# A change to a kernel

A Trainium2 kernel in Tile for eight cores. Each change is traced through the code before it is run; then its result is given, and at the end why.

## The inputs

From the reference program:

~~~python
kernel_name = 'mk_conv_attn_hybrid_d2_conv_nhwc768_r4_7e7bc7'
~~~

The reference program's inputs, by name, type and shape, before any split over the cores:

~~~text
x: bfloat16 [8, 32, 32, 192]
L0_conv_qkv_w: bfloat16 [192, 576]
L0_conv_qkv_b: bfloat16 [576]
L0_conv_proj_w: bfloat16 [192, 192]
L0_conv_proj_b: bfloat16 [192]
L0_conv_rel_pos_h: bfloat16 [63, 16]
L0_conv_rel_pos_w: bfloat16 [63, 16]
L1_attn_Wq: bfloat16 [192, 192]
L1_attn_bq: bfloat16 [192]
L1_attn_Wk: bfloat16 [192, 192]
L1_attn_bk: bfloat16 [192]
L1_attn_Wv: bfloat16 [192, 192]
L1_attn_bv: bfloat16 [192]
L1_ffn_W1: bfloat16 [16, 192, 192]
L1_ffn_b1: bfloat16 [16, 192]
L1_ffn_W2: bfloat16 [16, 192, 192]
L1_ffn_b2: bfloat16 [16, 192]
L1_ffn_Wg: bfloat16 [16, 192]
L1_ffn_bg: bfloat16 [16]
~~~

## The kernel

This version passes the check below. Parts that the changes do not touch are left out, as marked.

~~~python
import ml_dtypes
import numpy as np
from contextlib import ExitStack
import concourse.bass as bass
from concourse import mybir
from concourse.kernels.custom_comms.mesh import tile_mesh_allgather_device
BF = mybir.dt.bfloat16
F32 = mybir.dt.float32
U32 = mybir.dt.uint32
ACTF = mybir.ActivationFunctionType
OP = mybir.AluOpType
def input_shard_spec():
    return {"x": (("core_a", "core_b", "hbm"), None, None, None)}
def consts_np():
# ... lines 15 to 17 left out
    for kt in range(8):
# ... lines 19 to 28 left out
    ea = np.zeros((63, 8, 4, 2, 16))
    for tt in range(8):
# ... lines 31 to 36 left out
    eb = np.zeros((63, 32, 32))
    for qh in range(32):
        for kh in range(32):
            eb[qh - kh + 31, qh, kh] = 1.0
    c["eb"] = eb.reshape(63, 1024)
    sel = np.zeros((16, 16, 128))
    for e in range(16):
        sel[e, e, :] = 1.0
    c["sel"] = sel.reshape(16, 16 * 128)
    ch = np.arange(192)
# ... lines 47 to 53 stand in the diff
    cnp, gmat = consts_np()
    x = ins["x"]
    out = outs[0]
    with ExitStack() as es:
        cp = es.enter_context(tc.sbuf_pool(name="const", bufs=1))
        big = es.enter_context(tc.sbuf_pool(name="big", bufs=1))
        wk = es.enter_context(tc.sbuf_pool(name="work", bufs=2))
        pp = es.enter_context(tc.sbuf_pool(name="pp", bufs=5))
        scp = es.enter_context(tc.psum_pool(name="scp", bufs=1))
        up = es.enter_context(tc.psum_pool(name="up", bufs=1))
        mp = es.enter_context(tc.psum_pool(name="mp", bufs=1))
        dp = es.enter_context(tc.tile_pool(name="dp", bufs=1, space=bass.MemoryType.DRAM))
        def sb(name, shape, dt=BF, tag=None):
            return big.tile(shape, dt, name=name, tag=tag or name)
        def m32(name="m"):
# ... lines 69 to 74 stand in the diff
            arr = cnp[name].astype(ml_dtypes.bfloat16)
            d = nc.inline_tensor(arr, name="c_" + name)
            t = cp.tile(shape, BF, name="k_" + name)
            return d, t
        ident_d, ident = const("ident", [128, 128])
        SY.dma_start(out=ident[:], in_=ident_d[:])
        SY.dma_start(out=xsb[:, 0:4, :], in_=xv[:, 0:4, :])
        S.dma_start(out=xsb[:, 4:8, :], in_=xv[:, 4:8, :])
        relw = sb("relw", [63, 4, 32])
        relh = sb("relh", [63, 4, 32])
        V.memset(relw[:].rearrange("p a b -> p (a b)").bitcast(U32), 0)
        V.memset(relh[:].rearrange("p a b -> p (a b)").bitcast(U32), 0)
        S.dma_start(out=relw[:, :, 0:16], in_=ins["L0_conv_rel_pos_w"][:, :].unsqueeze(1).to_broadcast([63, 4, 16]))
        S.dma_start(out=relh[:, :, 0:16], in_=ins["L0_conv_rel_pos_h"][:, :].unsqueeze(1).to_broadcast([63, 4, 16]))
        eab = sb("eab", [63, 2048], tag="hx")
        ea, eb = eab[:, 0:1024], eab[:, 1024:2048]
# ... lines 91 to 94 left out
        SY.dma_start(out=w1A[:], in_=ins["L0_conv_qkv_w"][0:128, :])
        SY.dma_start(out=w1B[0:64, :], in_=ins["L0_conv_qkv_w"][128:192, :])
        SY.dma_start(out=w1B[64:65, :], in_=ins["L0_conv_qkv_b"][:].unsqueeze(0))
# ... lines 98 to 100 left out
        SY.dma_start(out=gmA[:], in_=gm_d[0:128, :])
        SY.dma_start(out=gmB[:], in_=gm_d[128:192, :])
        oha_d, oha = const("oha", [128, 1024])
        SY.dma_start(out=oha[:], in_=oha_d[:])
        ohb_d, ohb = const("ohb", [128, 128])
        SY.dma_start(out=ohb[:], in_=ohb_d[:])
# ... lines 107 to 111 left out
        ZZ = sb("ZZ", [128, 12288], tag="Z")
        ZA = ZZ[:, 0:8192].rearrange("p (a b c d e) -> p a b c d e", a=8, b=4, c=2, d=4)
        ZB = ZZ[:, 8192:12288].rearrange("p (a b c) -> p a b c", a=32, b=4)
# ... lines 115 to 135 left out
        KV = sb("KV", [128, 6144], tag="X1")
        Va1 = KV[:, 0:3072].rearrange("p (a b c) -> p a b c", a=8, b=12)
# ... lines 138 to 141 left out
        G.memset(oTB[64:65, :], 1.0)
        Va2 = sb("Va2", [128, 8, 12, 32])
        G.memset(Va2[:], 1.0)
        ones1 = cp.tile([1, 128], BF, name="ones1")
        G.memset(ones1[:], 1.0)
        px = scp.tile([128, 2048], F32, tag="sc4", name="px")
        xTA = px[:, 0:512].bitcast(BF)
        xTB = px[:, 512:1024].bitcast(BF)
        for tt in range(8):
# ... lines 151 to 156 stand in the diff
        for h in range(2):
            V.bn_stats(stA[:, h, :], xTA[:, h * 512:h * 512 + 512])
        mvA = wk.tile([128, 2], F32, tag="gmv", name="mvA")
        V.bn_aggr(mvA[:], stA[:])
        for h in range(2):
            V.bn_stats(stB[0:64, h, :], xTB[0:64, h * 512:h * 512 + 512])
        mvB = wk.tile([128, 2], F32, tag="gmv", name="mvB")
        V.bn_aggr(mvB[0:64, :], stB[0:64])
        V.tensor_copy(gs[0:64, 2:3], mvB[0:64, 0:1])
        V.scalar_tensor_tensor(gs[0:64, 3:4], mvB[0:64, 0:1], mvB[0:64, 0:1], mvB[0:64, 1:2], OP.mult, OP.add)
# ... lines 167 to 172 left out
        T.matmul(gps[0:64, 4:6], lhsT=gmB[:, 128:192], rhs=gs[0:64, 2:4], start=False, stop=True)
        def norm_coef(n, ps, nm):
            g = wk.tile([128, 2], F32, tag="ngg", name="ngg" + nm)
            V.tensor_copy(g[0:n, :], ps)
            var = wk.tile([128, 1], F32, tag="ngv", name="ngv" + nm)
            V.scalar_tensor_tensor(var[0:n, :], g[0:n, 0:1], g[0:n, 0:1], g[0:n, 1:2], OP.mult, OP.subtract)
            lv = wk.tile([128, 1], F32, tag="ngl", name="ngl" + nm)
            S.activation(lv[0:n, :], var[0:n, :], ACTF.Ln, scale=-1.0, bias=eps5[0:n, :])
            rs = wk.tile([128, 1], F32, tag="ngr", name="ngr" + nm)
            S.activation(rs[0:n, :], lv[0:n, :], ACTF.Exp, scale=-0.5)
# ... lines 183 to 208 stand in the diff
            c = slice(h * 512, h * 512 + 512)
            V.tensor_scalar(xnA[:, c], xTA[:, c], rsA[:], nbA[:], OP.mult, OP.add)
            S.activation(xnB[0:64, c], xTB[0:64, c], ACTF.Identity, scale=rsB[0:64, :], bias=nbB[0:64, :])
        Qa = [[sb("Qa%d%d" % (a, b), [128, 3, 512], tag="Q%d%d" % (a, b)) for b in range(2)] for a in range(2)]
        RW = sb("RW", [128, 3, 1024])
        def proj_T(dst_ps, w, g, sA_, sB_, blk):
            c = slice(blk * 512, blk * 512 + 512)
            T.matmul(dst_ps, lhsT=w[0][:, g].rearrange("p j c -> p (j c)"), rhs=sA_[:, c], start=True, stop=False)
            T.matmul(dst_ps, lhsT=w[1][:, g].rearrange("p j c -> p (j c)"), rhs=sB_[:, c], start=False, stop=True)
        def k1(g, blk):
            ps = m32("k1ps")
# ... lines 220 to 222 left out
        def q1_parts(g, blk, first=False):
            st = {}
            c = slice(blk * 512, blk * 512 + 512)
            ev = S.copy if first else V.tensor_copy
            def p0():
                ps = m32("q1ps")
                proj_T(ps[:], wq, g, xnA, xnB, blk)
                st["q"] = wk.tile([128, 512], BF, tag="qT", name="qT")
# ... lines 231 to 241 left out
            def pb():
# ... lines 243 to 248 left out
                ev(RW[:, g, c], rb[:])
            return [p0, pb, lambda: pa(0), lambda: pa(1)]
        def vproj(dst, sA_, sB_, wvA, wvB, t0):
            ps = m32("vps")
            for u in range(2):
                c = slice((t0 + u) * 128, (t0 + u) * 128 + 128)
                o = ps[:, u * 192:u * 192 + 192]
                T.matmul(o, lhsT=sA_[:, c], rhs=wvA, start=True, stop=False)
                T.matmul(o, lhsT=sB_[:, c], rhs=wvB, start=False, stop=True)
            V.tensor_copy(dst[:, t0:t0 + 2, :, 0:16], ps[:, 0:384].rearrange("p (t h c) -> p t h c", t=2, h=12))
# ... lines 259 to 276 stand in the diff
                if len(self.units) == self.size:
                    self.flush()
            def flush(self):
# ... lines 280 to 308 stand in the diff
            def tick(self):
                self.credit += self.rate
                while self.q and self.credit >= 1.0:
                    if isinstance(self.q[0], tuple):
                        if self.q[0] not in done:
                            return
                        self.q.pop(0)
                        continue
                    self.q.pop(0)()
                    self.credit -= 1.0
# ... lines 319 to 375 stand in the diff
            n = len(tts)
            mv = wk.tile([128, 4, 2], F32, tag="lmv", name="lmv")
            for i, tt in enumerate(tts):
                st = wk.tile([128, 6], F32, tag="lst", name="lst")
                V.bn_stats(st[:], t[:, tt, :])
                V.bn_aggr(mv[:, i, :], st[:])
            ve = wk.tile([128, 4], F32, tag="lve", name="lve")
            V.tensor_scalar(ve[:, 0:n], mv[:, 0:n, 1], 1e-5, None, OP.add)
            rs = wk.tile([128, 4], F32, tag="lrs", name="lrs")
            G.tensor_tensor(rs[:, 0:n], ve[:, 0:n], mhalf[:, 0:n], OP.pow)
            nb = wk.tile([128, 4], F32, tag="lnb", name="lnb")
            V.scalar_tensor_tensor(nb[:, 0:n], mv[:, 0:n, 0], -1.0, rs[:, 0:n], OP.mult, OP.mult)
            for i, tt in enumerate(tts):
                V.tensor_scalar(dst(i), t[:, tt, :], rs[:, i:i + 1], nb[:, i:i + 1], OP.mult, OP.add)
        def to_T(src, dA, dB, co, nt):
            tp = m16("ttp")
# ... lines 392 to 399 left out
        W = {}
        tn = {}
        def post1_parts(blk, O):
            st = {}
            off, n = blocks1[blk]
            nt = n // 128
            t0 = off // 128
            def proj(tp):
                ps = m32("pjp")
                for u in range(2):
                    tl = tp * 2 + u
                    c = slice(tl * 128, tl * 128 + 128)
                    o = ps[:, u * 192:u * 192 + 192]
                    T.matmul(o, lhsT=oTA[:, c], rhs=W["pw"][0][:], start=True, stop=False)
                    T.matmul(o, lhsT=oTB[:, c], rhs=W["pw"][1][:], start=False, stop=True)
                tt = t0 + tp * 2
                V.tensor_tensor(t1[:, tt:tt + 2, :].rearrange("p a b -> p (a b)"), ps[:, 0:384],
                                xsb[:, tt:tt + 2, :].rearrange("p a b -> p (a b)"), OP.add)
            def ln():
                st["tn"] = wk.tile([128, 4, 192], BF, tag="tn", name="tn")
                layernorm(t1, [t0 + i for i in range(nt)], lambda i: st["tn"][:, i, :])
            def fin():
                if blk == 0:
                    tn["A"] = sb("tnA", [128, 1024], tag="xnA")
                    tn["B"] = sb("tnB", [65, 1024], tag="xnB")
                    G.memset(tn["B"][64:65, :], 1.0)
                to_T(lambda tl: st["tn"][:, tl, :], tn["A"], tn["B"], off, nt)
            return ([lambda: to_T(lambda tl: O[:, tl, :], oTA, oTB, 0, nt)] + [lambda tp=tp: proj(tp) for tp in range(nt // 2)]
                    + [ln, fin])
        Q2, K2 = {}, {}
        def qk2_parts(blk):
            off, n = blocks1[blk]
            half = off // 512
            def one(g, which):
                if half not in Q2:
                    Q2[half] = sb("Q2_%d" % half, [128, 3, 512], tag="Q0%d" % half)
                    K2[half] = sb("K2_%d" % half, [128, 3, 512], tag="Q1%d" % half)
                w, d = (W["k2"], K2) if which == "k" else (W["q2"], Q2)
                ps = m32("qk2")
                c = slice(off, off + n)
                T.matmul(ps[:, 0:n], lhsT=w[0][:, g].rearrange("p j c -> p (j c)"), rhs=tn["A"][:, c], start=True, stop=False)
                T.matmul(ps[:, 0:n], lhsT=w[1][:, g].rearrange("p j c -> p (j c)"), rhs=tn["B"][:, c], start=False, stop=True)
                V.tensor_copy(d[half][:, g, off % 512:off % 512 + n], ps[:, 0:n])
            r = []
            for g in range(3):
                r.append(lambda g=g: one(g, "k"))
                r.append(lambda g=g: one(g, "q"))
                if g == 0:
                    for tp in range(n // 256):
                        r.append(lambda tp=tp: vproj(Va2, tn["A"], tn["B"], W["v2"][0][:], W["v2"][1][:], off // 128 + tp * 2))
            return r
        blocks1 = {0: (0, 512), 1: (512, 256), 2: (768, 256)}
        def scores1(units):
# ... lines 453 to 459 stand in the diff
                        kt = kts[i]
                        r = slice(32 * j, 32 * j + 32)
                        oo = o[:, i * n:(i + 1) * n]
                        if pas == 0:
                            T.matmul(oo, lhsT=Ka[r, g, kt * 128:kt * 128 + 128],
                                     rhs=Qa[kt // 4][off // 512][r, g, off % 512:off % 512 + n], start=True, stop=False)
# ... lines 466 to 473 stand in the diff
        def wload(name, wap, bap):
            a = sb(name + "A", [128, 192])
            b = sb(name + "B", [65, 192])
            SY.dma_start(out=a[:], in_=wap[0:128, :])
            SY.dma_start(out=b[0:64, :], in_=wap[128:192, :])
            SY.dma_start(out=b[64:65, :], in_=bap[:].unsqueeze(0))
            return a, b
        def load_w(n):
            ab = sb(n + "s", [128, 24, 192], tag="X2")
            a, b = ab[:, 0:16, :], ab[:, 16:24, :]
            SY.dma_start(out=a, in_=ins[n][:, 0:128, :].rearrange("e h d -> h e d"))
            for hf in range(2):
                SY.dma_start(out=b[64 * hf:64 * hf + 64, :, :], in_=ins[n][8 * hf:8 * hf + 8, 128:192, :].rearrange("e h d -> h e d"))
            return a, b
        def loads2():
            W["pw"] = wload("pw", ins["L0_conv_proj_w"], ins["L0_conv_proj_b"])
            W["q2s"] = wload("q2", ins["L1_attn_Wq"], ins["L1_attn_bq"])
            W["k2s"] = wload("k2", ins["L1_attn_Wk"], ins["L1_attn_bk"])
            W["v2"] = wload("v2", ins["L1_attn_Wv"], ins["L1_attn_bv"])
            W["wg"] = sb("wgs", [16, 192])
            SY.dma_start(out=W["wg"][:], in_=ins["L1_ffn_Wg"][:, :])
# ... lines 495 to 498 left out
            W["bg"] = sb("bgs", [1, 16])
            SY.dma_start(out=W["bg"][:], in_=ins["L1_ffn_bg"][:].unsqueeze(0))
            io_d = nc.inline_tensor(np.tile(np.arange(16, dtype=np.float32), (128, 1)), name="c_iota")
            W["iota"] = cp.tile([128, 16], F32, name="iota16")
# ... lines 503 to 508 left out
        W1p = sb("W1p", [128, 24, 192])
        W2p = sb("W2p", [128, 24, 192])
        def wt_parts(key, name, dst):
# ... lines 512 to 515 left out
            def pA(i0):
                ps = m16("wtp")
# ... lines 518 to 521 left out
            def pB(i0):
                ps = m16("wtp")
# ... lines 524 to 529 left out
        wgA = sb("wgA", [128, 16])
        wgB = sb("wgB", [128, 16])
        def wg_trans():
            ps = m16("wgp")
            T.transpose(ps[:, 0:16], W["wg"][:, 0:128], ident[0:16, 0:16])
            T.transpose(ps[:, 16:32], W["wg"][:, 64:192], ident[0:16, 0:16])
            V.tensor_copy(wgA[:], ps[:, 0:16])
            V.tensor_copy(wgB[:], ps[:, 16:32])
        wvA, wvB = w1A[:, 384:576], w1B[:, 384:576]
        vp = [lambda t0=t0: vproj(Va1, xnA, xnB, wvA, wvB, t0) for t0 in (0, 2, 4, 6)]
        wt1 = wt_parts("1s", "L1_ffn_W1", W1p)
        wt2 = wt_parts("2s", "L1_ffn_W2", W2p)
        prep = {
# ... lines 543 to 552 stand in the diff
        for blk in range(3):
            n = blocks1[blk][1]
            m = 512 // n
            for g in range(3):
# ... lines 557 to 572 stand in the diff
                    kt = kts[i]
                    r = slice(32 * j, 32 * j + 32)
                    k4 = (kt % 4) * 128
# ... lines 576 to 583 stand in the diff
        hx = sb("hx", [128, 8, 256], tag="hx")
# ... lines 585 to 689 stand in the diff
        def gather(t0, t1_):
            c = slice(t0 * 192, t1_ * 192)
            tile_mesh_allgather_device(tc, every[:, :, c], res[:, t0:t1_, :].rearrange("p t c -> p (t c)"), "R p f -> S p R f",
                                       replica_groups=GROUP)
            SY.dma_start(out=ov[:, :, c], in_=every[:, :, c])
        def merge(*ls):
            r = []
            n = max(len(l) for l in ls)
            for i in range(n):
                for l in ls:
                    if i < len(l):
                        r.append(l[i])
            return r
        def banks(blk, g, kts):
            off, n = blocks2[blk]
# ... lines 705 to 741 stand in the diff
~~~

## The check

Each version is built for the chip and then run in the instruction-level simulator with its race detector on. The run must end, and the outputs must be finite and agree with the reference within bounds. A version can fail by a data race, a semaphore race, a deadlock, NaN or inf, wrong values, a read of memory that it has not written, or a refusal by the build. The simulator fills memory that was never written with NaN and refuses most reads of bytes that still belong to an earlier tile. Tile gives a tile its slot at its first write; tiles of one tag take their slots in the order in which the code first writes them, while other ready work may be reordered; a deadlock over slots is found when the kernel is built.

## Change 1, to the kernel above

~~~diff
--- before.py
+++ after.py
@@ -47,7 +47,6 @@
     gm = (ch[:, None] // 6 == ch[None, :] // 6) / 6.0
     return c, gm
 GROUP = [list(range(8))]
-PRIO = 120
 def kernel(tc, ins, outs):
     nc = tc.nc
     V, S, G, T, SY = nc.vector, nc.scalar, nc.gpsimd, nc.tensor, nc.sync
@@ -69,6 +68,7 @@
             return mp.tile([128, 512], F32, tag="m", name=name)
         def m16(name="mb"):
             return mp.tile([128, 1024], BF, tag="m", name=name)
+        es.enter_context(tc.manual_schedule(engines={mybir.EngineType.PE}))
         xsb = sb("xsb", [128, 8, 192])
         xv = x[0].rearrange("h w c -> (h w) c").rearrange("(p t) c -> p t c", p=128)
         def const(name, shape):
@@ -151,6 +151,26 @@
             T.transpose(xTA[:, tt * 128:(tt + 1) * 128], xsb[:, tt, 0:128], ident[:])
         for tt in range(8):
             T.transpose(xTB[0:64, tt * 128:(tt + 1) * 128], xsb[:, tt, 128:192], ident[:])
+        def fill_rel():
+            zc = sb("zc", [128, 2048], tag="X2")
+            mh = scp.tile([128, 1024], F32, tag="sc2", name="mh")
+            mz = px[:, 1024:2048]
+            for h in range(2):
+                T.matmul(mh[:, h * 512:h * 512 + 512], lhsT=relh[:].rearrange("p a b -> p (a b)"), rhs=eb[:, h * 512:h * 512 + 512], start=True, stop=True)
+            for h in range(2):
+                T.matmul(mz[:, h * 512:h * 512 + 512], lhsT=relw[:].rearrange("p a b -> p (a b)"), rhs=ea[:, h * 512:h * 512 + 512], start=True, stop=True)
+            S.copy(zc[:, 1024:2048], mh[:])
+            S.copy(zc[:, 0:1024], mz)
+            za = ZA.rearrange("p a b c d e -> p (a b c) d e")
+            for j in range(4):
+                r = slice(32 * j, 32 * j + 32)
+                eng = (S.copy if j % 2 else V.tensor_copy)
+                eng(ZB[r, :, j, :], zc[r, 1024:2048].rearrange("p (a m) -> p a m", m=32))
+            for j in range(4):
+                r = slice(32 * j, 32 * j + 32)
+                eng = (S.copy if j % 2 else V.tensor_copy)
+                eng(za[r, :, j, 16:32], zc[r, 0:1024].rearrange("p (a m) -> p a m", m=16))
+        fill_rel()
         stA = wk.tile([128, 2, 6], F32, tag="gst", name="gstA")
         stB = wk.tile([128, 2, 6], F32, tag="gst", name="gstB")
         gs = wk.tile([128, 4], F32, tag="gs", name="gs")
@@ -183,26 +203,6 @@
             nb = wk.tile([128, 1], F32, tag="ngb", name="ngb" + nm)
             V.scalar_tensor_tensor(nb[0:n, :], g[0:n, 0:1], -1.0, rs[0:n, :], OP.mult, OP.mult)
             return rs, nb
-        def fill_rel():
-            zc = sb("zc", [128, 2048], tag="X2")
-            mh = scp.tile([128, 1024], F32, tag="sc2", name="mh")
-            mz = px[:, 1024:2048]
-            for h in range(2):
-                T.matmul(mh[:, h * 512:h * 512 + 512], lhsT=relh[:].rearrange("p a b -> p (a b)"), rhs=eb[:, h * 512:h * 512 + 512], start=True, stop=True)
-            for h in range(2):
-                T.matmul(mz[:, h * 512:h * 512 + 512], lhsT=relw[:].rearrange("p a b -> p (a b)"), rhs=ea[:, h * 512:h * 512 + 512], start=True, stop=True)
-            S.copy(zc[:, 1024:2048], mh[:])
-            S.copy(zc[:, 0:1024], mz)
-            za = ZA.rearrange("p a b c d e -> p (a b c) d e")
-            for j in range(4):
-                r = slice(32 * j, 32 * j + 32)
-                eng = (S.copy if j % 2 else V.tensor_copy)
-                eng(ZB[r, :, j, :], zc[r, 1024:2048].rearrange("p (a m) -> p a m", m=32))
-            for j in range(4):
-                r = slice(32 * j, 32 * j + 32)
-                eng = (S.copy if j % 2 else V.tensor_copy)
-                eng(za[r, :, j, 16:32], zc[r, 0:1024].rearrange("p (a m) -> p a m", m=16))
-        fill_rel()
         rsA, nbA = norm_coef(128, gps[:, 0:2], "A")
         rsB, nbB = norm_coef(64, gps[0:64, 4:6], "B")
         for h in range(2):
@@ -259,18 +259,25 @@
         U_all = {}
         done = set()
         class Stream:
-            def __init__(self, scores, scale, av):
-                self.scores, self.scale, self.av = scores, scale, av
+            def __init__(self):
+                self.kind = {}
                 self.cur = None
                 self.size = 4
+                self.sizes = 6
                 self.hist = []
                 self.ready = []
-                self.hook = None
+                self.hold = None
+            def start(self, size, sizes, hold=None):
+                self.flush()
+                self.size, self.sizes, self.hold = size, sizes, hold
             def bank(self, u):
                 if self.cur is None:
                     w = self.size
-                    self.cur = scp.tile([128, w * 512], F32, tag="sc%d" % w, name="sct")
-                    self.pt = pp.tile([128, w * 512], BF, tag="P%d" % w, name="P")
+                    if w == 3:
+                        self.cur = self.hold[:, 0:1536]
+                    else:
+                        self.cur = scp.tile([128, w * 512], F32, tag="sc%d" % w, name="sct")
+                    self.pt = pp.tile([128, w * 512], BF, tag="P%d" % max(w, 2) if w != 3 else "P4", name="P")
                     self.units = []
                 b = len(self.units)
                 self.units.append((u, self.cur[:, b * 512:b * 512 + 512], self.pt[:, b * 512:b * 512 + 512]))
@@ -280,29 +287,37 @@
                 if self.cur is None:
                     return
                 w = len(self.units) * 512
-                with tc.high_priority(offset=PRIO):
-                    self.scores(self.units)
-                    S.activation(self.pt[:, 0:w], self.cur[:, 0:w], ACTF.Exp, scale=self.scale)
+                scores, scale, _ = self.kind[self.units[0][0][4]]
+                scores(self.units)
+                S.activation(self.pt[:, 0:w], self.cur[:, 0:w], ACTF.Exp, scale=scale)
                 self.hist.append(self.units)
                 self.cur = None
-                self.size = 6 - self.size
+                self.size = self.sizes - self.size
+                bgd.run_urgent()
                 self.emit_av(2)
-                if self.hook:
-                    self.hook()
+                bgd.tick()
             def emit_av(self, keep):
                 while len(self.hist) > keep:
                     self.ready += self.hist.pop(0)
                 while len(self.ready) >= 4 or (keep == 0 and self.ready):
-                    self.av(self.ready[:4])
-                    self.ready = self.ready[4:]
+                    k = self.ready[0][0][4]
+                    b = [u for u in self.ready[:4] if u[0][4] == k]
+                    self.kind[k][2](b)
+                    self.ready = self.ready[len(b):]
             def drain(self):
                 self.flush()
                 self.emit_av(0)
+                bgd.run_urgent()
         class Background:
             def __init__(self):
                 self.q = []
                 self.credit = 0.0
                 self.rate = 0.0
+                self.urgent = []
+            def run_urgent(self):
+                u, self.urgent = self.urgent, []
+                for f in u:
+                    f()
             def add(self, fns, n):
                 self.q += list(fns)
                 self.rate = len(self.q) / float(max(n, 1))
@@ -319,57 +334,61 @@
                 if not self.q:
                     self.credit = 0.0
             def flush(self):
+                self.run_urgent()
                 while self.q:
                     f = self.q.pop(0)
                     if not isinstance(f, tuple):
                         f()
         bgd = Background()
         rcall = sb("rcall", [128, 192], F32)
-        def norm_o(g, n, U, O, rc):
+        def norm_o(g, n, U, O, rc, key):
             nt = n // 128
             ub = wk.tile([128, 512], BF, tag="ub", name="ub")
             V.tensor_copy(ub[:, 0:n], U[:, 0:n])
-            tp = m16("utp")
-            for tl in range(nt):
-                T.transpose(tp[:, tl * 128:(tl + 1) * 128], ub[:, tl * 128:(tl + 1) * 128], ident[:])
-            tv = tp[:, 0:n].rearrange("p (t j c) -> p t j c", t=nt, j=4)
-            r4 = rc.rearrange("p (t j o) -> p t j o", t=nt, j=4)
-            V.reciprocal(r4, tv[:, :, :, 16:17])
-            V.tensor_tensor(O[:, 0:nt, g * 64:(g + 1) * 64].rearrange("p t (j c) -> p t j c", j=4),
-                            tv[:, :, :, 0:16], r4.to_broadcast([128, nt, 4, 16]), OP.mult)
-        def make_av(Va, blocks, Os, rc0):
+            def rest():
+                tp = m16("utp")
+                for tl in range(nt):
+                    T.transpose(tp[:, tl * 128:(tl + 1) * 128], ub[:, tl * 128:(tl + 1) * 128], ident[:])
+                tv = tp[:, 0:n].rearrange("p (t j c) -> p t j c", t=nt, j=4)
+                r4 = rc.rearrange("p (t j o) -> p t j o", t=nt, j=4)
+                V.reciprocal(r4, tv[:, :, :, 16:17])
+                V.tensor_tensor(O[:, 0:nt, g * 64:(g + 1) * 64].rearrange("p t (j c) -> p t j c", j=4),
+                                tv[:, :, :, 0:16], r4.to_broadcast([128, nt, 4, 16]), OP.mult)
+                done.add(key)
+            bgd.urgent.append(rest)
+        FIRST = [(0, 0), (0, 1), (0, 2), (1, 0)]
+        def make_av(kind, Va, blocks, Os, rc0):
+            U = {}
+            st = {"k": 0}
             def av(units):
                 for i in range(max(len(u[0][2]) for u in units)):
                     for (u, _, p) in units:
-                        g, j, kts, blk = u
+                        g, j, kts, blk, _k = u
                         off, n = blocks[blk]
                         key = (blk, g)
                         if i >= len(kts):
                             continue
-                        if key not in U_all:
-                            if n <= 256:
-                                if "U2" not in U_all:
-                                    U_all["U2"] = up.tile([128, 512], F32, tag="u", name="U2")
-                                    U_all["k"] = 0
-                                h = U_all["k"] % 2
-                                U_all["k"] += 1
-                                U_all[key] = [U_all["U2"][:, h * 256:h * 256 + 256], 0]
+                        shared = kind == 2 and key in FIRST
+                        if key not in U:
+                            if kind == 2:
+                                if "t" not in st:
+                                    st["t"] = up.tile([128, 512], F32, tag="u", name="U2")
+                                h = st["k"] % 4
+                                st["k"] += 1
+                                U[key] = [st["t"][:, h * 128:h * 128 + 128], 0]
                             else:
-                                U_all[key] = [up.tile([128, 512], F32, tag="u", name="U"), 0]
-                        ent = U_all[key]
+                                U[key] = [up.tile([128, 512], F32, tag="u", name="U"), 0]
+                        ent = U[key]
                         kt = kts[i]
                         T.matmul(ent[0][32 * j:32 * j + 32, 0:n], lhsT=Va[:, kt, 4 * g + j, :], rhs=p[:, i * n:(i + 1) * n],
-                                 start=(kt == 0 and not (Va is Va2 and key == (0, 1))), stop=(kt == 7 and not (Va is Va2 and key == (0, 0))))
+                                 start=(kt == 0 and (not shared or key == FIRST[0])), stop=(kt == 7 and (not shared or key == FIRST[-1])))
                         ent[1] += 1
-                        if ent[1] == 32:
-                            if Va is Va2 and key == (0, 0):
-                                continue
-                            for k2 in ([(0, 0), key] if Va is Va2 and key == (0, 1) else [key]):
-                                gg = k2[1]
-                                c = rc0 + (off // 128) * 12 + gg * 4 * (n // 128)
-                                norm_o(gg, n, U_all[k2][0], Os[blk], rcall[:, c:c + 4 * (n // 128)])
-                                del U_all[k2]
-                                done.add((rc0, blk, gg))
+                        if ent[1] == 32 and (not shared or key == FIRST[-1]):
+                            for k2 in (FIRST if shared else [key]):
+                                b2, gg = k2
+                                c = rc0 + (blocks[b2][0] // 128) * 12 + gg * 4 * (n // 128)
+                                norm_o(gg, n, U[k2][0], Os[b2], rcall[:, c:c + 4 * (n // 128)], (kind, b2, gg))
+                                del U[k2]
             return av
         t1 = sb("t1", [128, 8, 192], F32)
         def layernorm(t, tts, dst):
@@ -453,7 +472,7 @@
             for i in range(max(len(u[0][2]) for u in units)):
                 for pas in range(2):
                     for (u, o, _) in units:
-                        g, j, kts, blk = u
+                        g, j, kts, blk, _k = u
                         off, n = blocks1[blk]
                         if i >= len(kts):
                             continue
@@ -466,8 +485,8 @@
                         else:
                             T.matmul(oo, lhsT=ohb[r, :], rhs=RW[r, g, off:off + n], start=False, stop=True)
         O1 = {b: sb("O1_%d" % b, [128, n // 128, 192]) for b, (_, n) in blocks1.items()}
-        s1 = Stream(scores1, 1.0, make_av(Va1, blocks1, O1, 0))
-        s1.hook = bgd.tick
+        sm = Stream()
+        sm.kind[1] = (scores1, 1.0, make_av(1, Va1, blocks1, O1, 0))
         k1(0, 0)
         for f in q1_parts(0, 0, True):
             f()
@@ -543,10 +562,10 @@
             (0, 0): vp[0:1] + [lambda: k1(0, 1)] + vp[1:] + [lambda: k1(1, 0)] + q1_parts(1, 0) + [lambda: k1(1, 1)],
             (0, 1): [lambda: k1(2, 0)] + q1_parts(2, 0) + [lambda: k1(2, 1)],
             (0, 2): q1_parts(0, 1) + q1_parts(1, 1),
-            (1, 0): q1_parts(2, 1) + [(0, 0, 2)],
+            (1, 0): q1_parts(2, 1) + [(1, 0, 2)],
             (1, 1): post1_parts(0, O1[0]),
             (1, 2): qk2_parts(0),
-            (2, 0): [(0, 1, 2)] + post1_parts(1, O1[1]),
+            (2, 0): [(1, 1, 2)] + post1_parts(1, O1[1]),
             (2, 1): qk2_parts(1),
             (2, 2): [],
         }
@@ -557,16 +576,13 @@
                 bgd.add(prep[(blk, g)], 9 if blk == 0 else 5)
                 for k0 in range(0, 8, m):
                     for j in range(4):
-                        s1.bank((g, j, list(range(k0, k0 + m)), blk))
-        s1.drain()
-        bgd.flush()
-        for f in post1_parts(2, O1[2]) + qk2_parts(2) + [wg_trans]:
-            f()
-        blocks2 = {0: (0, 256), 1: (256, 256), 2: (512, 256), 3: (768, 128), 4: (896, 128)}
+                        sm.bank((g, j, list(range(k0, k0 + m)), blk, 1))
+        nop = lambda: None
+        blocks2 = {b: (128 * b, 128) for b in range(8)}
         def scores2(units):
             for i in range(max(len(u[0][2]) for u in units)):
                 for (u, o, _) in units:
-                    g, j, kts, blk = u
+                    g, j, kts, blk, _k = u
                     off, n = blocks2[blk]
                     if i >= len(kts):
                         continue
@@ -576,8 +592,11 @@
                     T.matmul(o[:, i * n:(i + 1) * n], lhsT=K2[kt // 4][r, g, k4:k4 + 128],
                              rhs=Q2[off // 512][r, g, off % 512:off % 512 + n], start=True, stop=True)
         O2 = {b: sb("O2_%d" % b, [128, n // 128, 192]) for b, (_, n) in blocks2.items()}
-        s2 = Stream(scores2, float(1.0 / np.sqrt(192.0)), make_av(Va2, blocks2, O2, 96))
-        s2.hook = bgd.tick
+        sm.kind[2] = (scores2, float(1.0 / np.sqrt(192.0)), make_av(2, Va2, blocks2, O2, 96))
+        sm.flush()
+        hold = scp.tile([128, 2048], F32, tag="sc4", name="hold")
+        sm.start(3, 5, hold)
+        moe_ps = hold[:, 1536:2048]
         res = sb("res", [128, 8, 192], tag="res")
         every = sb("every", [128, 8, 1536], tag="Z")
         hpre = sb("hpre", [128, 8, 192])
@@ -585,105 +604,102 @@
         W["sel"] = sb("sel", [16, 16, 128], tag="RW")
         sel_d = nc.inline_tensor(cnp["sel"].astype(ml_dtypes.bfloat16), name="c_sel")
         SY.dma_start(out=W["sel"][:].rearrange("a b c -> a (b c)"), in_=sel_d[:])
-        def ffn(b, last=False):
-            off, n = blocks2[b]
-            nt = n // 128
-            t0 = off // 128
-            tts = list(range(t0, t0 + nt))
+        xslot = {}
+        def ffn(tt, last=False):
             st = {}
-            def trans3(src, ev):
+            def trans3(src):
                 tp = m16("t3")
-                for i in range(nt):
-                    for s, c0 in enumerate((0, 128, 64)):
-                        T.transpose(tp[:, s * n + i * 128:s * n + (i + 1) * 128], src(i)[:, c0:c0 + 128], ident[:])
-                Sx = wk.tile([128, 3, 256], BF, tag="Sx", name="Sx")
-                ev(Sx[:, :, 0:n], tp[:, 0:3 * n].rearrange("p (s t) -> p s t", s=3))
+                for s, c0 in enumerate((0, 128, 64)):
+                    T.transpose(tp[:, s * 128:(s + 1) * 128], src[:, c0:c0 + 128], ident[:])
+                Sx = wk.tile([128, 3, 128], BF, tag="Sx", name="Sx")
+                V.tensor_copy(Sx[:].rearrange("p a b -> p (a b)"), tp[:, 0:384])
                 return Sx
             def mask_mult(tg):
                 Sx, M = st["S"], st["M"]
-                mT = sb("mT", [128, 8, 3, 256], tag=tg)
-                Mv = M[:, :, 0:n].rearrange("p (m two) t -> p m two t", two=2)
-                def mul(eng, r, s, par):
+                mT = sb("mT", [128, 8, 3, 128], tag=tg)
+                Mv = M[:].rearrange("p (m two) t -> p m two t", two=2)
+                def mul(r, s, par):
                     k = r.stop - r.start
-                    eng.tensor_tensor(mT[r, :, s, 0:n], Sx[r, s, 0:n].unsqueeze(1).to_broadcast([k, 8, n]), Mv[r, :, par, :], OP.mult)
-                mul(V, slice(0, 64), 1, 0)
-                mul(V, slice(64, 128), 1, 1)
-                mul(V, slice(0, 128), 0, 0)
-                mul(V, slice(0, 128), 2, 1)
+                    V.tensor_tensor(mT[r, :, s, :], Sx[r, s, :].unsqueeze(1).to_broadcast([k, 8, 128]), Mv[r, :, par, :], OP.mult)
+                mul(slice(0, 128), 0, 0)
+                mul(slice(0, 64), 1, 0)
+                mul(slice(64, 128), 1, 1)
+                mul(slice(0, 128), 2, 1)
                 st["mT"] = mT
-            def moe(i, Wp, bs):
-                ps = m32("moe")
+            def moe(k0, k1_, Wp, bs):
                 mT = st["mT"]
-                for k in range(24):
-                    T.matmul(ps[:, 0:192], lhsT=mT[:, k // 3, k % 3, i * 128:(i + 1) * 128], rhs=Wp[:, k, :], start=(k == 0), stop=False)
-                T.matmul(ps[:, 0:192], lhsT=st["maskT"][:, i * 128:(i + 1) * 128], rhs=bs[:], start=False, stop=True)
-                return ps
+                o = moe_ps[:, 0:192]
+                for k in range(k0, k1_):
+                    T.matmul(o, lhsT=mT[:, k // 3, k % 3, :], rhs=Wp[:, k, :], start=(k == 0), stop=False)
+                if k1_ == 24:
+                    T.matmul(o, lhsT=st["maskT"][:], rhs=bs[:], start=False, stop=True)
             def load_M():
-                M = wk.tile([128, 16, 256], BF, tag="M", name="M", bufs=2)
+                M = wk.tile([128, 16, 128], BF, tag="M", name="M", bufs=3)
                 d = st["md"]
                 ts = d.tensor if hasattr(d, "tensor") else d
-                SY.dma_start(out=M[:, :, 0:n], in_=bass.AP(ts, d.offset, [[0, 128], [n, 16], [1, n]]))
+                SY.dma_start(out=M[:], in_=bass.AP(ts, d.offset, [[0, 128], [128, 16], [1, 128]]))
                 st["M"] = M
-            def a0():
-                V.tensor_tensor(t1[:, t0:t0 + nt, :], t1[:, t0:t0 + nt, :], O2[b][:], OP.add)
-                tx = wk.tile([128, 2, 256], BF, tag="tnx", name="tnx")
-                layernorm(t1, tts, lambda i: tx[:, i, 0:192])
-                V.tensor_copy(tx[:, 0:nt, 192:256], tx[:, 0:nt, 0:64])
-                st["S"] = trans3(lambda i: tx[:, i, :], V.tensor_copy)
-            def a1():
+            def a0d():
+                V.tensor_tensor(t1[:, tt, :], t1[:, tt, :], O2[tt][:, 0, :], OP.add)
+                tx = wk.tile([128, 256], BF, tag="tnx", name="tnx")
+                layernorm(t1, [tt], lambda i: tx[:, 0:192])
+                V.tensor_copy(tx[:, 192:256], tx[:, 0:64])
+                st["tx"] = tx
+            def a0p():
+                st["S"] = trans3(st["tx"])
+            def a1a():
                 Sx = st["S"]
                 lp = m32("lg")
-                for i in range(nt):
-                    c = slice(i * 128, i * 128 + 128)
-                    o = lp[:, i * 16:i * 16 + 16]
-                    T.matmul(o, lhsT=Sx[:, 0, c], rhs=wgA[:], start=True, stop=False)
-                    T.matmul(o, lhsT=Sx[64:128, 2, c], rhs=wgB[64:128, :], start=False, stop=False)
-                    T.matmul(o, lhsT=ones1[:], rhs=W["bg"][:], start=False, stop=True)
-                lg = wk.tile([128, 2, 16], F32, tag="lgs", name="lgs")
-                V.tensor_copy(lg[:, 0:nt, :].rearrange("p a b -> p (a b)"), lp[:, 0:16 * nt])
-                mk = wk.tile([128, 2, 16], BF, tag="mk", name="mk")
-                for i in range(nt):
-                    mx = wk.tile([128, 8], F32, tag="mx", name="mx")
-                    ix = wk.tile([128, 8], U32, tag="ix", name="ix")
-                    V.max_with_indices(mx[:], ix[:], lg[:, i, :])
-                    xf = wk.tile([128, 1], F32, tag="xf", name="xf")
-                    V.tensor_copy(xf[:], ix[:, 0:1])
-                    V.tensor_scalar(mk[:, i, :], W["iota"][:], xf[:], None, OP.is_equal)
+                o = lp[:, 0:16]
+                T.matmul(o, lhsT=Sx[:, 0, :], rhs=wgA[:], start=True, stop=False)
+                T.matmul(o, lhsT=Sx[64:128, 2, :], rhs=wgB[64:128, :], start=False, stop=False)
+                T.matmul(o, lhsT=ones1[:], rhs=W["bg"][:], start=False, stop=True)
+                lg = wk.tile([128, 16], F32, tag="lgs", name="lgs")
+                V.tensor_copy(lg[:], o)
+                mk = wk.tile([128, 16], BF, tag="mk", name="mk")
+                mx = wk.tile([128, 8], F32, tag="mx", name="mx")
+                ix = wk.tile([128, 8], U32, tag="ix", name="ix")
+                V.max_with_indices(mx[:], ix[:], lg[:])
+                xf = wk.tile([128, 1], F32, tag="xf", name="xf")
+                V.tensor_copy(xf[:], ix[:, 0:1])
+                V.tensor_scalar(mk[:], W["iota"][:], xf[:], None, OP.is_equal)
+                st["mk"] = mk
+            def a1b():
                 mtp = m16("mtp")
-                for i in range(nt):
-                    T.transpose(mtp[0:16, i * 128:(i + 1) * 128], mk[:, i, :], ident[:])
-                maskT = wk.tile([16, 256], BF, tag="maskT%d" % b, name="maskT", bufs=1)
-                V.tensor_copy(maskT[:, 0:n], mtp[0:16, 0:n])
+                T.transpose(mtp[0:16, 0:128], st["mk"][:], ident[:])
+                maskT = wk.tile([16, 128], BF, tag="maskT%d" % tt, name="maskT", bufs=1)
+                V.tensor_copy(maskT[:], mtp[0:16, 0:128])
                 st["maskT"] = maskT
                 if last:
-                    mb = scp.tile([128, 2048], F32, tag="sc4", name="mb")
-                    for e in range(16):
-                        T.matmul(mb[:, e * 128:(e + 1) * 128], lhsT=W["sel"][:, e, :], rhs=maskT[:, 0:128], start=True, stop=True)
-                    M = wk.tile([128, 16, 256], BF, tag="M", name="M", bufs=2)
+                    M = wk.tile([128, 16, 128], BF, tag="M", name="M", bufs=3)
                     for h in range(2):
-                        S.copy(M[:, h * 8:h * 8 + 8, 0:128], mb[:, h * 1024:h * 1024 + 1024].rearrange("p (e t) -> p e t", e=8))
+                        mb = scp.tile([128, 1024], F32, tag="sc2", name="mb")
+                        for e in range(8):
+                            T.matmul(mb[:, e * 128:(e + 1) * 128], lhsT=W["sel"][:, h * 8 + e, :], rhs=maskT[:], start=True, stop=True)
+                        S.copy(M[:, h * 8:h * 8 + 8, :].rearrange("p e t -> p (e t)"), mb[:])
                     st["M"] = M
                 else:
-                    d = dp.tile([16, n], BF, tag="md%d" % b, name="md%d" % b)
-                    SY.dma_start(out=d[:], in_=maskT[:, 0:n])
+                    d = dp.tile([16, 128], BF, tag="md%d" % tt, name="md%d" % tt)
+                    SY.dma_start(out=d[:], in_=maskT[:])
                     st["md"] = d[:]
                     load_M()
-            def a3(i):
-                hp = moe(i, W1p, W["b1"])
-                if last:
-                    S.activation(hx[:, t0 + i, 0:192], hp[:, 0:192], ACTF.Gelu)
-                else:
-                    V.tensor_copy(hpre[:, t0 + i, :], hp[:, 0:192])
+            def m1(k0):
+                moe(k0, k0 + 6, W1p, W["b1"])
+                if k0 == 18:
+                    if last:
+                        S.activation(hx[:, tt, 0:192], moe_ps[:, 0:192], ACTF.Gelu)
+                    else:
+                        V.tensor_copy(hpre[:, tt, :], moe_ps[:, 0:192])
             def b0():
-                G.tensor_copy(hx[:, t0:t0 + nt, 192:256], hx[:, t0:t0 + nt, 0:64])
-                st["S"] = trans3(lambda i: hx[:, t0 + i, :], V.tensor_copy)
-            def b2(i):
-                yp = moe(i, W2p, W["b2"])
-                V.tensor_tensor(res[:, t0 + i, :], yp[:, 0:192], t1[:, t0 + i, :], OP.add)
-            A = [a0, a1]
-            B = [lambda: mask_mult("X1")] + [lambda i=i: a3(i) for i in range(nt)]
-            C = [b0, lambda: mask_mult("X2")] + [lambda i=i: b2(i) for i in range(nt)]
-            return A, B, C, (load_M if not last else (lambda: None))
+                G.tensor_copy(hx[:, tt, 192:256], hx[:, tt, 0:64])
+                st["S"] = trans3(hx[:, tt, :])
+            def m2(k0):
+                moe(k0, k0 + 6, W2p, W["b2"])
+                if k0 == 18:
+                    V.tensor_tensor(res[:, tt, :], moe_ps[:, 0:192], t1[:, tt, :], OP.add)
+            return {"a0d": a0d, "a0p": a0p, "a1a": a1a, "a1b": a1b, "ld": (load_M if not last else nop),
+                    "x1": lambda: mask_mult("X1"), "m1": [lambda k0=k0: m1(k0) for k0 in (0, 6, 12, 18)],
+                    "b0": b0, "x2": lambda: mask_mult("X2"), "m2": [lambda k0=k0: m2(k0) for k0 in (0, 6, 12, 18)]}
         def gelu(t0, t1_):
             S.activation(hx[:, t0:t1_, 0:192], hpre[:, t0:t1_, :], ACTF.Gelu)
         ov = out[:, :, :, :].rearrange("r h w c -> r (h w c)").rearrange("r (p f) -> p r f", p=128)
@@ -705,37 +721,56 @@
             m = 512 // n
             for k0 in range(0, len(kts), m):
                 for j in range(4):
-                    s2.bank((g, j, kts[k0:k0 + m], blk))
+                    sm.bank((g, j, kts[k0:k0 + m], blk, 2))
         lo, hi = [0, 1, 2, 3], [4, 5, 6, 7]
-        nop = lambda: None
         F = {b: ffn(b, b == 4) for b in range(5)}
         bgd.add(wt1 + wt2, 16)
         lo, hi = [0, 1, 2, 3, 4, 5], [6, 7]
-        banks(0, 0, lo)
-        banks(0, 1, lo)
-        banks(0, 0, hi)
-        banks(0, 1, hi)
-        banks(0, 2, lo + hi)
-        bgd.add([(96, 0, 2)] + F[0][0] + [nop] * 3 + F[0][1], 14)
-        for g in range(3):
-            banks(1, g, lo + hi)
-        bgd.add([(96, 1, 2)] + F[1][0] + [nop] * 3 + F[1][1] + [lambda: gelu(0, 4), F[0][3]], 10)
-        for g in range(2):
-            banks(2, g, lo + hi)
-        bgd.add(F[0][2] + [F[1][3]] + F[1][2] + [lambda: gather(0, 4)], 6)
-        banks(2, 2, lo + hi)
-        bgd.add([(96, 2, 2)] + F[2][0] + [nop] * 3 + F[2][1], 8)
-        for g in range(3):
-            banks(3, g, lo + hi)
-        bgd.add([(96, 3, 2)] + F[3][0] + [nop] * 3 + [lambda: gelu(4, 6), F[2][3]] + F[3][1] + F[2][2] + [lambda: gather(4, 6)], 8)
-        for g in range(3):
-            banks(4, g, lo + hi)
-        s2.drain()
+        F = {t: ffn(t, t == 7) for t in range(8)}
+        def stage_a(t):
+            f = F[t]
+            return [(2, t, 2), f["a0d"], f["a0p"], f["a1a"], f["a1b"]]
+        def stage_c(t):
+            f = F[t]
+            return [f["ld"], f["b0"], f["x2"]] + f["m2"]
+        bgd.add([(1, 2, 2)] + post1_parts(2, O1[2]) + qk2_parts(2), 7)
+        for (b, g) in FIRST:
+            banks(b, g, lo)
         bgd.flush()
-        for f in F[4][0]:
+        bgd.add([wg_trans] + wt1 + wt2, 10)
+        for (b, g) in FIRST:
+            banks(b, g, hi)
+        for b in range(1, 8):
+            l = stage_a(b - 1)
+            if b >= 2:
+                f = F[b - 2]
+                l = l[:2] + [f["m1"][0], l[2], f["m1"][1], l[3], f["m1"][2], l[4], f["m1"][3]]
+            l += [nop, F[b - 1]["x1"]]
+            if b == 5:
+                l += [lambda: gelu(0, 4)] + stage_c(0)
+            if b == 6:
+                l += stage_c(1) + stage_c(2)
+            if b == 7:
+                l += [lambda: gelu(4, 6)] + stage_c(3) + [lambda: gather(0, 4)] + stage_c(4) + stage_c(5)
+            bgd.add(l, 9)
+            for g in range(1 if b == 1 else 0, 3):
+                banks(b, g, lo + hi)
+        sm.drain()
+        bgd.flush()
+        for f in stage_a(7)[1:]:
+            f()
+        gather(4, 6)
+        for f in F[6]["m1"]:
             f()
         gelu(6, 7)
-        F[3][3]()
-        for f in F[4][1] + F[3][2] + F[4][2]:
+        F[6]["ld"]()
+        F[7]["x1"]()
+        for f in F[7]["m1"]:
+            f()
+        for k in ("b0", "x2"):
+            F[6][k]()
+        for f in F[6]["m2"]:
+            f()
+        for f in stage_c(7):
             f()
         gather(6, 8)
~~~

### Trace

1. Hunks in order.
 - `PRIO` is removed.
 - `tc.manual_schedule(engines={mybir.EngineType.PE})` is entered, covering every PE instruction after it.
 - `fill_rel` moves ahead of the statistics (`px` banks 2-3, tag `sc2`, `zc` in tag `X2`).
 - `Stream` becomes one object with kinds, sizes and `hold`. `high_priority` goes, `run_urgent` comes in, and `bgd.tick` is called directly in place of the hook.
 - `norm_o` defers its transposes to `urgent`. `make_av` packs four 128-column U regions in the tag `u` bank.
 - `s1.drain()` and `bgd.flush()` between the phases go. `blocks2` becomes eight blocks of 128.
 - `hold` takes tag `sc4`: banks 0-2 for scores, bank 3 as `moe_ps`.
 - `ffn` works per 128-token tile (tags `X1`, `X2`, `M`, `m`).
 - The final schedule is rewritten. The context line `bgd.add(wt1 + wt2, 16)` stays, and a second `wt1 + wt2` is added.

2. PSUM space. `sc4` is 4 banks, `sc2` 2, `u` 1 and `m` 1, which makes 8 of 8. `mh`, `mb` and the two-bank scores are all [128, 1024] fp32, or 2 banks. `moe_ps[:, 0:192]` lies in bank 3 of `hold`, apart from scores in columns 0:1536. It fits.

3. `fill_rel` moved. `mz = px[:, 1024:2048]` is banks 2-3 of `px`, while `xTA` and `xTB` use columns 0:1024. Its inputs `relh`, `relw`, `ea` and `eb` are loaded in code above the new place. On PE it now precedes the `gps` matmuls and needs nothing from them. Closed by those disjoint columns.

4. Shared U bank. FIRST holds four keys with `h` = 0..3. `start` is true only for FIRST[0] at `kt == 0`; later keys find clear bits on their columns and overwrite, the idiom the Trainium skill's PSUM page allows for disjoint columns in one bank. Bits belong to quadrants, and each `j` starts its own quadrant in FIRST[0]. Units per key are 8 (lo) and 4 (hi), with 4·(4+2+2) = 32 matmuls, matching `ent[1] == 32`. Values hold.

5. Could four `ub` copies with `bufs=2` block PE? FIRST ends at unit 48 of phase 2, and flush boundaries run 3, 5, 8, ..., 45, 48, 50, 53. When the batch 46-48 is popped, 45 units were there with 44 consumed, so exactly one batch of 4 is emitted and none of (1,1). The next flush calls `bgd.run_urgent()` before `emit_av(2)`, so rest 1 to rest 4 precede the `av` of (1,1) on PE. Rest 1 needs only `ub` 1, then frees the slot for `ub` 3. Closed.

6. Is K2 for kt 4,5 written before `scores2` with the flush gone? In phase 1 block 2 has 48 units with boundaries 4, 6, 10, 12, 16, 18, ..., 48: 5 flushes in g=0, 5 in g=1 and 6 in g=2. `prep[(2, 2)]` is empty, so `rate = len(q)/5` and 6 ticks empty the queue. The key (1,1,2) is done at the third flush of block 2, through `rest`. In emission order, `qk2_parts(1)` comes before phase 2. Fine in that order, but where those parts sit on PE needs a further look.

7. What do `qk2_parts(1)` write, and who still holds that slot? `blocks1[1] = (512, 256)`, so `half = 1`: `Q2[half] = sb("Q2_%d" % half, ..., tag="Q0%d" % half)` is tag `Q01`, and `K2[1]` is tag `Q11`, in pool `big` with `bufs=1`. These are the tags of `Qa[0][1]` and `Qa[1][1]`. `scores1` reads `rhs=Qa[kt // 4][off // 512]`; for block 2, `off` = 768, so index 1, `Qa[0][1]` for kt 0-3 and `Qa[1][1]` for kt 4-7, at every g up to 2. The old tiles are released only after the scores of (2, 2).

8. When are these parts emitted? `bgd.add(prep[(2, 1)], 5)` appends 7 functions: k and q for g=0, one `vproj`, then k and q for g=1 and g=2. The queue left from (2, 0) is at most `post1_parts(1)`: one `to_T`, one `proj`, `ln`, `fin`, which had credit saved up while the tuple blocked. At a rate of at least 7/5 per tick, five ticks of (2, 1) reach `one(0, "k")` and `one(0, "q")`. All 16 units of (2, 2) are still to come, with the last flush at boundary 48.

9. The PE stream by hand from there, in program order.
 - `one(0, "k")`: `ps = m32("qk2")` takes the only `m` bank, and two matmuls run. Then `V.tensor_copy(d[half][:, g, ...], ps[:, 0:n])` is the first write of `K2_1`. It needs slot `Q11`, held by `Qa[1][1]` until the (2, 2) scores have been read by PE.
 - The next PE user of `m` is `one(0, "q")`, another `m32`, or the `m16` of a `rest` in `run_urgent`. Its first write needs the single `m` slot, held until that V copy has run.
 - The (2, 2) score matmuls that read `Qa[1][1]` come later on PE.
 So PE waits for `m`, `m` waits for the V copy, the copy waits for `Q11`, and `Q11` waits for later PE instructions.

10. Does anything open the cycle? Before the change, scores ran under `tc.high_priority(offset=PRIO)` and PE work was the scheduler's to reorder, so the ready `scores1` matmuls could overtake the blocked `m` user. Now `high_priority` is gone, and manual scheduling of PE, by its name, keeps PE in the code's order. V being free to reorder does not help, since its copy lacks a slot. The `m` tag has one buffer (`mp`, `bufs=1`), so no second bank exists. Block 0's part escapes: `half = 0` uses `Q00`/`Q10`, whose readers in block 0 are already emitted when `prep[(1, 2)]` runs.

11. Remaining places. `wt1 + wt2` are queued twice; whether the second run reloads tag `X2` stands in lines left out, so no verdict rests there. `m1` chunks of one tile finish before the next `m2` starts in `moe_ps`, since the queue is sequential. For tile 7, `M` is filled from `mb` in tag `sc2`, all 16 experts written before `x1`.

12. Weighing. The step 9 cycle comes in phase 1, before any `ffn` or duplicated load matters, and does not depend on timing: slots and PE order fix it. The forecast is a slot deadlock found while the kernel is built, the one uncertainty being how strictly manual scheduling holds PE to code order.

Verdict before the run: it deadlocks (chance of passing: 9 in 100).

### Result

The version deadlocked.

~~~text
concourse.bass_interp.DeadlockException: Deadlock detected!
Tile sel_2107 (needed by I-2108, InstDMACopy from kernel.py::606) is waiting for a slot of tag 'RW' of pool 'big' (bufs=1); all of that tag's slots are held by RW_262.
Tile L1_ffn_W2s_2218 (needed by I-2219, InstDMACopy from kernel.py::503) is waiting for a slot of tag 'X2' of pool 'big' (bufs=1); all of that tag's slots are held by L1_ffn_W1s_369.
Tile K2_1_1841 (needed by I-1845, InstTensorCopy from kernel.py::461) is waiting for a slot of tag 'Q11' of pool 'big' (bufs=1); all of that tag's slots are held by Qa11_261.
Tile qk2_1875 (needed by I-1876, InstMatmult from kernel.py::459) is waiting for a slot of tag 'm' of pool 'mp' (bufs=1); all of that tag's slots are held by qk2_1842.
If the tiles on a line above must be live at the same time, raise bufs= for their tag or give some of them another tag.
Core 0, ins I-1877, InstMatmult from kernel.py::460 deadlocked waiting for instruction I-1876, InstMatmult from kernel.py::459 to start in instruction I-1877
Core 0, ins I-1878, InstTensorCopy from kernel.py::461 deadlocked waiting for instruction I-1877, InstMatmult from kernel.py::460 to complete in instruction I-1878
Core 0, ins I-1881, InstMatmult from kernel.py::483 deadlocked waiting for instruction I-1877, InstMatmult from kernel.py::460 to start in instruction I-1881
Core 0, ins I-1882, InstMatmult from kernel.py::483 deadlocked waiting for instruction I-1881, InstMatmult from kernel.py::483 to start in instruction I-1882
Core 0, ins I-1883, InstMatmult from kernel.py::486 deadlocked waiting for instruction I-1881, InstMatmult from kernel.py::483 to start in instruction I-1883
Core 0, ins I-1883, InstMatmult from kernel.py::486 deadlocked waiting for instruction I-1882, InstMatmult from kernel.py::483 to start in instruction I-1883
Core 0, ins I-1884, InstMatmult from kernel.py::486 deadlocked waiting for instruction I-1883, InstMatmult from kernel.py::486 to start in instruction I-1884
[cut]
~~~

## Trying a fix

Steps 7 to 9 found it: K2_1_1841 waits on `Q11` held by Qa11_261, and qk2_1875 on `m` held by qk2_1842. The parts must follow all `scores1`. Step 11's duplicated `wt1` likely keeps L1_ffn_W1s_369 in `X2` past L1_ffn_W2s_2218, so the stale queueing goes too.

~~~diff
--- before.py
+++ after.py
@@ -567,5 +567,5 @@
             (1, 2): qk2_parts(0),
             (2, 0): [(1, 1, 2)] + post1_parts(1, O1[1]),
-            (2, 1): qk2_parts(1),
+            (2, 1): [],
             (2, 2): [],
         }
@@ -595,4 +595,7 @@
         sm.kind[2] = (scores2, float(1.0 / np.sqrt(192.0)), make_av(2, Va2, blocks2, O2, 96))
         sm.flush()
+        bgd.flush()
+        for f in qk2_parts(1):
+            f()
         hold = scp.tile([128, 2048], F32, tag="sc4", name="hold")
         sm.start(3, 5, hold)
@@ -725,5 +728,4 @@
         lo, hi = [0, 1, 2, 3], [4, 5, 6, 7]
         F = {b: ffn(b, b == 4) for b in range(5)}
-        bgd.add(wt1 + wt2, 16)
         lo, hi = [0, 1, 2, 3, 4, 5], [6, 7]
         F = {t: ffn(t, t == 7) for t in range(8)}
~~~

All PE readers of `Qa[0][1]` and `Qa[1][1]` now precede the first writes of `Q2_1` and `K2_1`, so both slots can be freed. The seven parts still precede the first use of kt 4, at unit 5 of phase 2. No tile is added. The remaining `wt1 + wt2` precedes the first `m1` in the queue. The risks are the left-out lines of `wt_parts` and a later fault in phase 2 that the deadlock hid. Chance of passing: 77 in 100.

The patched version read memory that it had not written, or went out of bounds.

~~~text
concourse.bass_interp.WorkerFailure: Worker process crashed during simulation: 1 (exit code 1), 2 (exit code 1), 3 (exit code 1), 4 (exit code 1), 5 (exit code 1), 6 (exit code 1), 7 (exit code 1), 8 (exit code 1)
Worker 1 raised RuntimeError: Attempt to read data for psum tensor sct_2131 (id: 142) accessed memory that's potentially conflicting with
- sct_2051 (line 279, id: 133)
(The other workers' errors are in this exception's `raised`, and on stderr.)
~~~

### A second try, on top of the first

The first try removed the deadlock; the run now meets a fault that it hid. sct_2131 still shows bytes of sct_2051. With `n = 128`, a unit holds `m = 4` key tiles, but `lo` has six and `hi` two. Each key of `FIRST` therefore gives units of `kts[4:6]`, and `scores2` writes only 2·128 = 256 of their 512 columns. The first flush of phase 2 takes units 1 to 3 into `hold`. The next takes units 4 and 5 into an `sc2` tile, and unit 5 is the first short one. `S.activation(self.pt[:, 0:w], self.cur[:, 0:w], ...)` reads 1024 columns, 256 of them unwritten. The change to 128-column blocks set this off under the kept second `lo, hi` line. Removing it restores the printed split of four and four, which fills every bank.

~~~diff
--- before.py
+++ after.py
@@ -728,5 +728,4 @@
         lo, hi = [0, 1, 2, 3], [4, 5, 6, 7]
         F = {b: ffn(b, b == 4) for b in range(5)}
-        lo, hi = [0, 1, 2, 3, 4, 5], [6, 7]
         F = {t: ffn(t, t == 7) for t in range(8)}
         def stage_a(t):
~~~

Each unit of phase 2 now writes 4·128 = 512 columns, so each exp reads written data. A key still gets 32 matmuls. The low halves in `FIRST` make 16 units, and `bgd.flush()` completes keys 6 and 7 before the high halves. The batch that reaches unit 32 leaves one unit of (1, 1), whose `av` comes after the rests. Remaining risks are the left-out `wt_parts` lines and the new FFN and gather order, not yet reached. Chance of passing: 80 in 100.

The patched version passed the check.

The run confirms both repairs together; the patched version was not run on a chip. They cure the faults, but the seven parts lose their overlap with the last `scores1`, and `vproj` is delayed without need. The first cause's "must follow all `scores1`" holds only while the tags are shared. Its account of `wt1` guessed at left-out lines, and deleting the first queueing was not tested alone. `flush` still assumes full units.

## Why change 1 failed

With `bufs=1`, a tile's first write needs the slot that its predecessor has left. Where one engine keeps code order, the predecessor's last reads there must not stand behind anything that waits for that write. The code order of PE comes from `tc.manual_schedule(engines={mybir.EngineType.PE})`.

Before the change the tags were the same, but PE was not held to code order, so the scheduler could put ready scores ahead of a blocked `m` user.

The second rule is that an exp may read only columns of its tile that scores have written. Before the change it held: blocks of 256 columns take two key tiles per unit, which divides both six and two, and the 128-column blocks took all eight at once. Whether tag `X2` would deadlock alone was not run.

On a chip. The build stops while the instructions are being ordered, so no program exists and nothing reaches a chip.

The trace in hindsight. The forecast of a slot deadlock was right, and steps 7 to 9 decided it. Step 10 read the meaning of manual scheduling from its name; I-1881 waiting for I-1877 to start settles that PE kept code order.

The trace did not reach the second fault. Step 4 counted 8 and 4 units per key and 32 matmuls, and both counts hold for that split, but it did not ask how many columns each unit fills. Its own sum 4·(4+2+2) contains the short units. With the split of four and four in the patched version, FIRST makes 32 units and not the 48 of step 5.

Step 3 took the loads of `ea` and `eb` partly from left-out lines. Step 11 left the doubled `wt1 + wt2` open for the same reason, and no run shown settles it: the patched version queues them once, a hunk that passed only together with the others.

To carry over. When a change fixes one engine to code order, check each tag whose slot a new tile takes over, whatever its `bufs`: if an instruction of that engine cannot run until the new tile's first write, the last use of the old tile in that slot must not stand behind that instruction. When a change alters a block size, check also that each piece still fills all that its reader takes.
